# A change to a kernel

A Trainium2 kernel in raw Bass. Each change is traced through the code before it is run; then its result is given, and at the end why.

## The inputs

The reference program's inputs, by name, type and shape:

~~~text
L0_attn_x: float32 [2, 1024, 256]
L0_attn_W_qkv: float32 [768, 256]
L0_attn_b_qkv: float32 [768]
L0_attn_W_out: float32 [256, 256]
L0_attn_b_out: float32 [256]
L0_ffn_gate_w: float32 [16, 256]
L0_ffn_expert_up_w: float32 [16, 352, 256]
L0_ffn_expert_down_w: float32 [16, 256, 176]
L0_ffn_shared_up_w: float32 [704, 256]
L0_ffn_shared_down_w: float32 [256, 352]
L0_c: float32 [2, 256]
L0_wmod: float32 [256, 1536]
~~~

## The kernel

This version passes the check below. Parts that the changes do not touch are left out, as marked.

~~~python
from contextlib import ExitStack
import concourse.bass as bass
from concourse import mybir
F32 = mybir.dt.float32
F32R = mybir.dt.float32r
BF16 = mybir.dt.bfloat16
F16 = mybir.dt.float16
I32 = mybir.dt.int32
U32 = mybir.dt.uint32
ALU = mybir.AluOpType
ACT = mybir.ActivationFunctionType
AX = mybir.AxisListType
P = 128
B, S, H = 2, 1024, 256
NH, HD = 16, 16
T = B * S
KH = H // P
NT = T // P
CH = 512
NC = T // CH
TPC = CH // P
HG = 4
NG = NH // HG
NIT = B * NG
# ... lines 25 to 28 left out
NE, EI = 16, 176
NGR, TOPG, TOPK = 4, 2, 4
EPG = NE // NGR
SI = 2 * EI
TAIL = EI - P
UPW = KH * 2 * EI
HIW = UPW + H
EW = 2 * HIW + H
RAW = HIW + H
NSH = SI // EI
NW = NSH + NE
NB = T * TOPK // P + NE - 1
# ... lines 41 to 43 left out
STR = T + P
SPARE = NB - T * TOPK // P
XROWS = NE * STR + SPARE * P
# ... lines 47 to 49 left out
MAGIC = float(3 * 2 ** 22)
# ... lines 51 to 60 left out
ROWS = [(i, True, 0, (i + 1) * P) for i in range(TPC)]
for _i in range(TPC, KT):
    ROWS += [(_i, False, 0, CH), (_i, True, CH, (_i + 1) * P - CH)]
STEPS = [(qc, kt) for qc in range(S // CH) for kt in range(TPC * (qc + 1))]
NS = len(STEPS)
UNITS = len(ROWS) * HG
HEADS = NS * HG
# ... lines 68 to 108 left out
QK_RING = 3
# ... lines 110 to 119 left out
POST_PE = {
    -2: [("turn_out",)], 0: [("ta", 3, 0), ("ta", 3, 1)], 1: [("h", 2, 0), ("h", 2, 1)], 2: [("pj", 3, 0)],
    3: [("lg", 2), ("pj", 3, 1)], 6: [("px", 2)], 8: [("h", 3, 0), ("h", 3, 1)], 9: [("lg", 3)],
    13: [("px", 3), ("cnt",)], 16: [("tab",)],
}
LATE_ACT = {
    (4, 3): [("ta", 0, 0)], (4, 4): [("ta", 0, 1)], (5, 0): [("root", 0)], (5, 3): [("ta", 1, 0)],
    (5, 4): [("ta", 1, 1)], (5, 10): [("h", 0, 0)], (5, 11): [("h", 0, 1)],
# ... lines 128 to 156 stand in the diff
    **{(4, 41 + t): [("aggr", 0, t)] for t in range(TPC)}, (4, 45): [("vars", 0)], (5, 24): [("res", 1, 0)],
    (5, 34): [("res", 1, 1)], **{(5, 36 + t): [("stats", 1, t)] for t in range(TPC)},
    **{(5, 41 + t): [("aggr", 1, t)] for t in range(TPC)}, (5, 45): [("vars", 1)], (6, 1): [("soft", 0)],
    **{(6, 5 + i): [("route", 0, 1 + i, 2 + i)] for i in range(23)},
    (6, 38): [("route", 0, 24, 25)], **{(6, 40 + i): [("route", 0, 25 + i, 26 + i)] for i in range(5)},
    (6, 47): [("soft", 1)],
# ... lines 163 to 168 stand in the diff
POST_DVE = {
    -2: [("norm", 15)], -1: [("rows", 2, t) for t in range(TPC)], 2: [("res", 3, 0)], 3: [("res", 3, 1), ("soft", 2)],
# ... lines 171 to 181 stand in the diff
    use, count = {}, {"t": 0, 0: 0, 1: 0}
    def book(piece, bank):
        use[piece] = (bank, count[bank])
        count[bank] += 1
    def work(piece, early):
        if piece[0] not in WORK_BANK:
# ... lines 188 to 192 left out
        for what, i in ORDER:
# ... lines 194 to 202 left out
        for piece in POST_PE[s]:
            work(piece, False)
    return use
USE = bank_uses()
S_FIRST = 13
def shared(tiles):
    return [("s", t, i) for t in tiles for i in range(NSH)]
UN = shared(range(S_FIRST)) + [("r", b, 0) for b in range(NB)] + shared(range(S_FIRST, NT))
NU = len(UN)
TURNS = [u for u in range(NU) if UN[u][2] == 0]
TURN_OF = [sum(1 for v in TURNS if v <= u) - 1 for u in range(NU)]
EVICTS = [u for u in range(NU) if UN[u][0] == "r" or UN[u][2] == NSH - 1]
# ... lines 215 to 224 stand in the diff
    return sum(1 for u in EVICTS[:i] if UN[u][0] == kind)
def stored_before(i, slot):
    return sum(1 for k, u in enumerate(EVICTS[:i]) if UN[u][0] == "r" and k % YRING == slot)
SEL_DONE, POS_DONE, ROUTE_STEPS, TOT_STEPS, N_FCONST, PADS_MADE = 24, 26, 30, 13, 11, 5
def program(nc, x, wqk, bqk, wv, bv, wout, bout, cT, wmod, wgate, wexp, qkd, modrows, h2d, xd, padd, zd, out):
    with ExitStack() as ctx:
        def sem(name):
            return ctx.enter_context(nc.semaphore(name))
# ... lines 233 to 243 left out
        KEEP, ROWSZ, ATT, OUTSZ, EARLY = 18560, 7168, 110592, 28672, 47872
        BASE = 16512
        keep = Area(BASE, KEEP)
        X = keep.put("X", [P, NT, H], F32)
# ... lines 248 to 250 left out
        ident = keep.put("ident", [P, P], F32)
# ... lines 252 to 260 left out
        rows = Area(BASE + KEEP, ROWSZ)
# ... lines 262 to 265 left out
        rows = Area(BASE + KEEP, ROWSZ)
# ... lines 267 to 271 left out
        W4 = rows.put("W4", [P, NT, TOPK], F32)
# ... lines 273 to 275 left out
        ebt = rows.put("ebt", [1, NB + 1], I32)
        rbt = rows.put("rbt", [1, NB + 1], I32)
        ytmp = [rows.put(f"ytmp{i}", [P, TOPK], F32) for i in range(2)]
        att0 = BASE + KEEP + ROWSZ
# ... lines 280 to 294 left out
        OT = [outs.put(f"OT{i}", [P, CH], F32) for i in range(2)]
# ... lines 296 to 308 left out
        raw = Qs[2][:, :, :, :].rearrange("p a j c -> p (a j c)").bitcast(F32)
# ... lines 310 to 319 left out
        W = nc.alloc_sbuf_tensor_at("W", [P, NW, EW], F32R, offset=att0)
        Wraw = [nc.alloc_sbuf_tensor_at(f"Wraw{k}", [P, RAW], F32, offset=att0 + (k * EW + HIW) * 4) for k in range(NW)]
        under = Area(early0, att0 + NW * EW * 4 - early0)
        AT = under.put("AT", [P, KH, CH], F32)
        Wog = under.put("Wog", [P, B, KH, H], F32)
        hv = under.put("hv", [P, KH, CH], F32)
        SBr = under.put("SBr", [P, B, H], F32)
# ... lines 327 to 333 stand in the diff
        estr = late.put("estr", [P, NE], F32)
        xh = [late.put(f"xh{i}", [P, H], F32R) for i in range(2)]
# ... lines 336 to 342 left out
        Dr = [late.put(f"Dr{i}", [P, H], F32R) for i in range(2)]
        GBr = late.put("GBr", [P, B, H], F32)
# ... lines 345 to 353 left out
        rt = {name: late.put("rt_" + name, [P, TPC] + shape, F32) for name, shape in (
            ("max", []), ("sum", []), ("rec", []), ("logit", [NE]), ("exp", [NE]), ("kept", [NE]), ("group", [NGR]),
            ("ggt", [NGR, NGR]), ("geq", [NGR, NGR]), ("grank", [NGR]), ("gsel", [NGR]), ("val", [8]),
            ("wsum", []), ("weps", []), ("wrec", []))}
        top = late.put("top", [P, TPC, 8], U32)
# ... lines 359 to 364 stand in the diff
        PADM = nc.alloc_sbuf_tensor_at("PADM", [P, NE + SPARE, META], F32, offset=Y0_AT)
        PADZ = nc.alloc_sbuf_tensor_at("PADZ", [P, H], F32, offset=Y0_AT + 1024)
        allb = [ctx.enter_context(nc.psum_tensor(f"bank{i}", [P, CH], F32))[:, :] for i in range(8)]
        mbank, ebank, pvb, tb = allb[0:RING], allb[RING:2 * RING], allb[6], allb[7]
        wbank = {"t": tb, 0: allb[0], 1: allb[1]}
        xbank, ubank, abank, ybank = allb[3], allb[4:6], allb[6], allb[7]
# ... lines 371 to 411 left out
        e_ps = sem("e_ps")
        exp_done = sem("exp_done")
        masked = sem("masked")
        pv_done = sem("pv_done")
# ... lines 416 to 437 left out
        tot_step = sem("tot_step")
        tab_ps = sem("tab_ps")
        tab_ready = sem("tab_ready")
# ... lines 441 to 447 left out
        w_raw = [sem(f"landed{i}") for i in range(NW)]
        z_in = w_raw[0:NT]
        w_hi = sem("w_hi")
        w_tail = sem("w_tail")
        w_dt = sem("w_dt")
        w_lo = sem("w_lo")
        pads = sem("pads")
# ... lines 455 to 463 left out
        al_done = sem("al_done")
        y_ps = sem("y_ps")
# ... lines 466 to 472 stand in the diff
        W_DMAS = 3
        N_CONST = 5 + SLOTS
        block = ctx.enter_context(nc.Block())
        def before(eng, piece):
            bank, n = USE[piece]
            if n:
                eng.wait_ge(bank_read[bank], n)
        def was_read(eng, piece):
            bank, n = USE[piece]
            eng.wait_ge(bank_read[bank], n + 1)
# ... lines 483 to 488 left out
        def load_outputs(queue, t):
            if t == FINAL[0]:
                for i in range(YRING):
# ... lines 492 to 497 stand in the diff
                ops.tensor_tensor(hl[c % 2][:, k, :], OT[k][:, :], hh[c % 2][:, k, :].bitcast(F32),
                                  ALU.subtract).then_inc(hT_low, 1)
# ... lines 500 to 512 left out
        def rows_waits(eng, c, t):
            eng.wait_ge(rstd2_done, c + 1)
# ... lines 515 to 527 left out
        def _(sp):
# ... lines 529 to 547 left out
            def write_tile(c, i):
                b, half, m = c // (S // CH), c % (S // CH), M_ORDER[i]
                sp.wait_ge(parts_done[b], 4 * half + i + 1)
                rows = qkd[m // KH, b, (m % KH) * P:(m % KH + 1) * P, :, half * CH:(half + 1) * CH]
# ... lines 552 to 577 left out
            def pad_experts():
                sp.wait_ge(prow_ready, 1)
                sp.wait_ge(pad_kept, 16 * 4)
                _, first = nc.values_load_multi_w_load_instructions(
                    prow[0:1, 0:NE], engines=(mybir.EngineType.SP,), min_val=0, max_val=NE * STR - P)
# ... lines 583 to 599 stand in the diff
                    write_tile(1, 0)
                    write_tile(1, 1)
# ... lines 602 to 640 left out
            where, whose = {}, {}
# ... lines 642 to 650 left out
                    if UN[v][0] == "r":
                        sp.wait_ge(yix_step, 2 * UN[v][1] + 2)
# ... lines 653 to 668 stand in the diff
                    "a p w -> p (a w)")).then_inc(g_in[i % GRING], 16)
            for s in range(-SP_AHEAD, NU + 2):
                u = s + SP_AHEAD
                for piece in POST_SP.get(s, ()):
                    if piece[0] == "rows":
                        store_rows(piece[1])
                    if piece[0] == "pads":
# ... lines 676 to 682 left out
            for k in range(NT // 2):
                sp.wait_ge(fin_done, 2 * k + 2)
                sp.dma_start(out[2 * k * P:(2 * k + 2) * P, :].rearrange("(t p) h -> p t h", p=P),
                             X[:, 2 * k:2 * k + 2, :]).then_inc(out_done, 16)
            sp.wait_ge(out_done, 16 * (NT // 2))
        @block.gpsimd
        def _(pool):
# ... lines 690 to 730 left out
            def setup():
# ... lines 732 to 780 left out
            def make_rows(c, t):
                n, b = c * TPC + t, c // (S // CH)
                rows_waits(pool, c, t)
                nc.gpsimd.tensor_scalar(chosen(c)[:, t, 0:H], X[:, n, :], mv2[:, t, 0:1], rstd2[:, t:t + 1],
                                        ALU.subtract, ALU.mult).then_inc(h_step, 1)
                pool.wait_ge(h_step, 2 * n + 1)
# ... lines 787 to 798 stand in the diff
                    nc.gpsimd.tensor_copy(chosen(c)[:, :, H + TOPK:ROWW], TQ[:, c * TPC:(c + 1) * TPC, :]).then_inc(meta, 1)
                    pool.wait_ge(route_step, c * ROUTE_STEPS + POS_DONE)
                    pool.wait_ge(meta, c + 1)
                for i in range(lo, hi):
                    t, j = i // TOPK, i % TOPK
                    nc.gpsimd.indirect_dma_start(
                        out=xd, out_offset=bass.IndirectOffsetOnAxis(ap=pos[:, c * TPC + t, j:j + 1], axis=0),
                        in_=chosen(c)[:, t, :], in_offset=None).then_inc(xs_out[c], 16)
            def work(piece):
                what = piece[0]
                if what == "setup":
                    setup()
                if what == "bias":
                    add_bias(piece[1])
                if what == "const":
                    constants()
# ... lines 815 to 821 stand in the diff
                    make_pads()
            def body(n, at, first, last):
                if n == -1:
                    return
                for s in range(NS):
                    if on_diagonal(s):
                        for pair in range(HG // 2):
                            k = masked_before(s) + pair
                            pool.wait_ge(exp_done, n * (EXP * HEADS) + EXP * (HG * s + 2 * pair + 2))
# ... lines 831 to 837 left out
            def add_shared(t):
                i = EVICT_OF[UN.index(("s", t, NSH - 1))]
                pool.wait_ge(y_read, i + 1)
                nc.gpsimd.tensor_tensor(X[:, t, :], X[:, t, :], Y[i % YRING][:, :], ALU.add).then_inc(x_add, 1)
            def scatter_block(u):
                i, b = EVICT_OF[u], UN[u][1]
                pool.wait_ge(y_read, i + 1)
                pool.wait_ge(yix_step, 2 * b + 2)
# ... lines 846 to 857 stand in the diff
                if s >= 2 and UN[s - 2][0] == "s" and UN[s - 2][2] == NSH - 1:
# ... lines 859 to 866 stand in the diff
            nc.scalar.activation(cE[:, 0], cS[:, :, :], ACT.Exp, scale=-1.0).then_inc(negc_exp, 1)
            def root_first(c):
# ... lines 869 to 873 left out
            nc.scalar.activation(Wqkh[:, :, :], Wqk, ACT.Copy).then_inc(wsplit_hi, 1)
            root_first(1)
            act.wait_ge(v_in, 32)
            nc.scalar.activation(Wvh[:, :, :], Wv, ACT.Copy).then_inc(wsplit_hi, 1)
            def hT_evict(c):
                b = c // (S // CH)
                for k in range(KH):
# ... lines 881 to 886 left out
                    nc.scalar.activation(OT[k][:, :], allb[k], ACT.Identity,
                                         scale=modT[:, 2 + k, b:b + 1], bias=modT[:, k, b:b + 1]).then_inc(hT_ready, 1)
                    if c >= 2:
                        act.wait_ge(v_ps, 2 * (c - 1))
                    nc.scalar.activation(hh[c % 2][:, k, :], allb[k], ACT.Identity,
                                         scale=modT[:, 2 + k, b:b + 1], bias=modT[:, k, b:b + 1]).then_inc(hT_ready, 1)
# ... lines 893 to 896 left out
            for c in range(NC):
                if c + 2 < NC:
                    root_first(c + 2)
                for i, m in enumerate(M_ORDER):
                    n = 4 * c + i
                    bank = allb[QK_RING + n % QK_RING]
# ... lines 903 to 909 left out
                    nc.scalar.activation(PT[c % 2][:, 0, m, :], bank, ACT.Identity,
                                         bias=Bqk[:, m:m + 1]).then_inc(qk_read, 1)
# ... lines 912 to 920 left out
            def copy_out(c, k):
                act.wait_ge(aT_ps, KH * c + k + 1)
                nc.scalar.activation(AT[:, k, :], bank_of(("ta", c, k)), ACT.Copy).then_inc(read_of(("ta", c, k)), 1)
            def copy_rows(c, k):
# ... lines 925 to 927 left out
                nc.scalar.activation(hv[:, k, :], bank_of(("h", c, k)), ACT.Copy).then_inc(read_of(("h", c, k)), 1)
            def root(c):
                act.wait_ge(ln2_step, LN_STEPS * (c + 1))
                nc.scalar.activation(rstd2[:, :], rvar2[:, :], ACT.Sqrt).then_inc(rstd2_done, 1)
            def exponential(c):
                was_read(act, ("lg", c))
                nc.scalar.activation(rt["exp"][:, :, :], rt["logit"][:, :, :], ACT.Exp).then_inc(rexp_done, 1)
            def load_words(k):
                if k == 0:
                    act.wait_ge(staged_v[LAST_SLOT], 16 * (1 + (NIT - 1) // SLOTS))
                if k == 3:
                    act.wait_ge(e_ps, 6 * HEADS)
                    act.wait_ge(pv_done, 6 * NS)
# ... lines 941 to 960 stand in the diff
                    copy_out(piece[1], piece[2])
                if what == "h":
                    copy_rows(piece[1], piece[2])
                if what == "root":
                    root(piece[1])
                if what == "exp":
# ... lines 967 to 1008 left out
            def act_high(u):
# ... lines 1010 to 1012 left out
                nc.scalar.activation(ah[u % 2][:, :], abank[:, 0:2 * P], ACT.Copy).then_inc(ah_done, 1)
            def copy_block(u):
                i = EVICT_OF[u]
                act.wait_ge(y_ps, u + 1)
                if i >= YRING:
                    if UN[EVICTS[i - YRING]][0] == "r":
                        act.wait_ge(y_sc[i % YRING], 16 * stored_before(i, i % YRING))
                    else:
                        act.wait_ge(x_add, kind_before(i - YRING + 1, "s"))
                nc.scalar.activation(Y[i % YRING][:, :], ybank[:, 0:H], ACT.Copy).then_inc(y_read, 1)
            for s in range(-2, NU + 2):
                if 0 <= s < NU:
                    gate_unit(s)
                if 1 <= s <= NU:
                    act_high(s - 1)
                if s + 2 < NU and UN[s + 2][2] == 0:
                    turn_high(s + 2)
                if s >= 2 and UN[s - 2][0] == "r":
# ... lines 1031 to 1036 stand in the diff
                k = c * LN_STEPS
                tiles = range(c * TPC, (c + 1) * TPC)
                cols = slice(c * TPC, (c + 1) * TPC)
                dve.wait_ge(x_in[c], 16)
                for t in tiles:
                    nc.vector.bn_stats(stats[:, t, :], X[:, t, :]).then_inc(ln_step, 1)
                for i, t in enumerate(tiles):
# ... lines 1044 to 1046 left out
                nc.vector.tensor_scalar(vare[:, cols], mv[:, cols, 1], EPS, None, ALU.add).then_inc(ln_step, 1)
# ... lines 1048 to 1063 left out
            def row_maximum(n, u):
                i, diag, _, w = ROWS[u // HG]
# ... lines 1066 to 1217 left out
                nc.vector.tensor_copy(AT[:, k, :], bank_of(("ta", c, k))).then_inc(read_of(("ta", c, k)), 1)
            def soften(c):
                bank = bank_of(("lg", c))
# ... lines 1221 to 1226 left out
            def route(c, lo, hi):
# ... lines 1228 to 1238 left out
                tt, ts, red = nc.vector.tensor_tensor, nc.vector.tensor_scalar, nc.vector.tensor_reduce
# ... lines 1240 to 1268 left out
                if lo <= did[0] < hi:
# ... lines 1270 to 1275 left out
                    nc.vector.tensor_reduce(RK[:, :, :], pv, AX.X, ALU.add).then_inc(route_step, 1)
# ... lines 1277 to 1284 left out
            def totals():
                def after(k):
                    dve.wait_ge(tot_step, k)
                ts, tt, red = nc.vector.tensor_scalar, nc.vector.tensor_tensor, nc.vector.tensor_reduce
                counts = bank_of(("cnt",))[:, 0:NE]
                dve.wait_ge(cnt_ps, 1)
                tt(prow[:, :], counts, estr[:, :], ALU.add).then_inc(prow_ready, 1)
                ts(nb1[:, :], counts, 1.0 / P, (P - 1.0) / (2 * P), ALU.mult, ALU.add).then_inc(read_of(("cnt",)), 1)
# ... lines 1293 to 1299 stand in the diff
                ts(gap[:, :], nblk[:, :], -1.0, float(SLOT_ROWS), ALU.mult, ALU.add).then_inc(tot_step, 1)
                after(4)
                red(ends[:, :], pv, AX.X, ALU.add).then_inc(tot_step, 1)
                after(5)
                ts(cmp[:, :], ends[:, :], part[:, 0:1], None, ALU.is_le).then_inc(tot_step, 1)
                after(6)
                tt(cgap[:, :], cmp[:, :], gap[:, :], ALU.mult).then_inc(tot_step, 1)
                red(ecol[:, :], cmp[:, :], AX.X, ALU.add).then_inc(tot_step, 1)
                after(8)
                red(rsum[:, :], cgap[:, :], AX.X, ALU.add).then_inc(tot_step, 1)
                ts(eclip[:, :], ecol[:, :], NE - 1.0, None, ALU.min).then_inc(tot_step, 1)
                after(10)
                tt(rcol[:, :], rsum[:, :], part[:, :], ALU.add).then_inc(tot_step, 1)
                ts(dg[:, 0, :], ident[:, 0:NB + 1], eclip[:, 0:1], None, ALU.mult).then_inc(tot_step, 1)
                after(12)
                ts(dg[:, 1, :], ident[:, 0:NB + 1], rcol[:, 0:1], None, ALU.mult).then_inc(tot_step, 1)
# ... lines 1316 to 1325 stand in the diff
                    residual(piece[1], piece[2])
                if what == "stats":
# ... lines 1328 to 1338 left out
                if what == "route":
                    route(piece[1], piece[2], piece[3])
                if what == "norm":
                    normalise(piece[1])
                if what == "tot":
# ... lines 1344 to 1349 stand in the diff
                        row_maximum(0, u)
                        if u == max(OVER, HG * TPC):
# ... lines 1352 to 1397 left out
            def multiply_unit(u):
# ... lines 1399 to 1405 left out
                nc.vector.tensor_tensor(a[:, P + 64:P + 64 + TAIL], up[:, EI + P:2 * EI], sg[u % 2][:, P:EI],
                                        ALU.mult).then_inc(a_done, 1)
            def act_low(u):
                dve.wait_ge(ah_done, u + 1)
                if u >= 2:
                    dve.wait_ge(y_ps, u - 1)
                nc.vector.tensor_tensor(al[u % 2][:, :], abank[:, 0:2 * P], ah[u % 2][:, :].bitcast(F32),
                                        ALU.subtract).then_inc(al_done, 1)
            def gate_shared(u):
                i, t = EVICT_OF[u], UN[u][1]
                dve.wait_ge(y_ps, u + 1)
                if u == EVICTS[0]:
                    dve.wait_ge(modrow_in, 48)
                if i >= YRING:
                    if UN[EVICTS[i - YRING]][0] == "r":
                        dve.wait_ge(y_sc[i % YRING], 16 * stored_before(i, i % YRING))
                    else:
# ... lines 1423 to 1436 stand in the diff
                if 1 <= s <= NU:
                    act_low(s - 1)
                if s + 2 < NU and UN[s + 2][2] == 0:
                    turn_low(s + 2)
                if s >= 2 and UN[s - 2][0] == "s" and UN[s - 2][2] == NSH - 1:
# ... lines 1442 to 1449 stand in the diff
                for n, m in enumerate(ms):
                    for k in range(KH):
                        ins = nc.tensor.matmul(bank[:, n * B:(n + 1) * B], Wm[:, k, m * P:(m + 1) * P],
                                               cS[:, k, :], start=(k == 0), stop=(k == KH - 1))
                ins.then_inc(mod_ps, 1)
            def mod_rows(m, n):
                for k in range(KH):
                    ins = nc.tensor.matmul(allb[2][0:B, 0:n * H], cS[:, k, :], Wm[:, k, m * H:(m + n) * H],
                                           start=(k == 0), stop=(k == KH - 1))
                ins.then_inc(mod_ps, 1)
            def gate_rows():
                for b in range(B):
                    for k in range(KH):
                        ins = nc.tensor.matmul(allb[0][:, b * H:(b + 1) * H], cB[:, k, b, :],
                                               Wm[:, k, 2 * H:3 * H], start=(k == 0), stop=(k == KH - 1))
                ins.then_inc(gate_ps, 1)
            def turn(c):
                for k in range(KH):
# ... lines 1468 to 1471 left out
                    for t in range(TPC):
                        ins = nc.tensor.transpose(allb[k][:, t * P:(t + 1) * P], xn[c % 2][:, t, k * P:(k + 1) * P], ident[:, :])
# ... lines 1474 to 1490 left out
            for c in range(NC):
# ... lines 1492 to 1498 left out
                for i, m in enumerate(M_ORDER):
# ... lines 1500 to 1502 left out
                    for k in range(KH):
                        for a, (w, h) in enumerate(((Wqkh, hh), (Wqkh, hl), (Wqkl, hh))):
                            ins = nc.tensor.matmul(allb[QK_RING + n % QK_RING], w[:, k, m * P:(m + 1) * P],
# ... lines 1506 to 1519 left out
                for v in range(2):
                    if c:
                        pe.wait_ge(v_read, 2 * (c - 1) + v + 1)
                    for u in range(2):
                        t0 = (2 * v + u) * P
                        for k in range(KH):
                            for a, (h, w) in enumerate(((hh, Wvh), (hl, Wvh), (hh, Wvl))):
                                ins = nc.tensor.matmul(allb[6 + v][:, u * H:(u + 1) * H], h[c % 2][:, k, t0:t0 + P],
# ... lines 1528 to 1588 left out
                    ins = nc.tensor.transpose(bank_of(("ta", c, k))[:, t * P:(t + 1) * P], src, ident[:, :])
# ... lines 1590 to 1620 left out
            def count_earlier(c):
# ... lines 1622 to 1628 left out
                for n in range(c * TPC + TPC - 1):
                    first = max(0, n + 1 - c * TPC)
                    ins = nc.tensor.matmul(
# ... lines 1632 to 1635 left out
            def count_all():
                before(pe, ("cnt",))
                for n in range(NT):
                    ins = nc.tensor.matmul(bank_of(("cnt",))[:, 0:NE], ones[:, :], SEL[:, n, :],
# ... lines 1640 to 1644 left out
                nc.tensor.matmul(bank_of(("tab",))[:, 0:2 * (NB + 1)], ones[:, :],
                                 dg[:, :, :].rearrange("p a n -> p (a n)"), start=True, stop=True).then_inc(tab_ps, 1)
# ... lines 1647 to 1702 left out
            products(NIT - 1, (NIT - 1) % SLOTS, NS - 1)
            pe.wait_ge(exp_done, NIT * EXP * HEADS)
            expert = {}
            def words(u, first, n, rows=P):
# ... lines 1707 to 1713 stand in the diff
                if i:
                    pe.wait_ge(xl_done, i)
                for k in range(KH):
                    ins = nc.tensor.transpose(xbank[:, k * P:(k + 1) * P], G[i % GRING][:, k * P:(k + 1) * P], ident[:, :])
                ins.then_inc(t1_ps, 1)
            def up_unit(u):
# ... lines 1720 to 1724 left out
                if kind == "s":
                    pe.wait_ge(w_lo, half + 1)
# ... lines 1727 to 1736 stand in the diff
                for k in range(KH):
                    for n, (x_part, first) in enumerate(((xh, 0), (xh, HIW), (xl, 0))):
                        ins = nc.tensor.matmul(ubank[u % 2][:, 0:2 * EI], x_part[i % 2][:, k * P:(k + 1) * P],
                                               words(u, first + k * 2 * EI, 2 * EI), start=(k == 0 and n == 0),
                                               stop=(k == KH - 1 and n == 2))
                ins.then_inc(u_ps, 1)
            def turn_act(u):
# ... lines 1744 to 1746 left out
                else:
                    pe.wait_ge(ot_ready, 2 * NIT)
                for k in range(2):
                    ins = nc.tensor.transpose(abank[:, k * P:(k + 1) * P], act_a[u % 2][:, k * P:(k + 1) * P], ident[:, :])
                ins.then_inc(t2_ps, 1)
            def down_unit(u):
                kind, _, half = UN[u]
                first, last = kind == "r" or half == 0, kind == "r" or half == NSH - 1
# ... lines 1755 to 1770 left out
                nc.tensor.matmul(ybank[:, 0:H], al[u % 2][0:TAIL, tl], words(u, 2 * HIW, H, TAIL), start=False,
                                 stop=last, skip_group_check=True).then_inc(y_ps, 1)
            for s in range(-2, NU + 2):
                if 0 <= s < NU:
                    up_unit(s)
                if 1 <= s <= NU:
                    turn_act(s - 1)
                if s + 2 < NU and UN[s + 2][2] == 0:
                    turn_unit(s + 2)
                if s >= 2:
# ... lines 1781 to 1786 stand in the diff
    from concourse.bass_utils import run_bass_kernel_spmd as run
    def kmajor(w):
# ... lines 1789 to 1833 left out
~~~

## The check

Each version is built for the chip and then run in the instruction-level simulator with its race detector on. The run must end, and the outputs must be finite and agree with the reference within bounds. A version can fail by a data race, a semaphore race, a deadlock, NaN or inf, wrong values, a read of memory that it has not written, or a refusal by the build. The simulator fills memory that was never written with NaN and refuses most reads of bytes that still belong to an earlier tile.

## Change 1, to the kernel above

~~~diff
--- before.py
+++ after.py
@@ -128,29 +128,26 @@
     (6, 1): [("exp", 0)], (6, 0): [("root", 1), ("load", 0), ("load", 1), ("load", 2)],
     (6, 2): [("load", 3), ("load", 4), ("load", 5)], (6, 5): [("hi", 0)],
     (6, 9): [("h", 1, 0)], (6, 10): [("h", 1, 1)], (7, 0): [("exp", 1)], (7, 1): [("load", 6), ("load", 7)],
-    (7, 2): [("hi", 1)], (7, 6): [("hi", 2)],
+    (7, 2): [("hi", 1)], (7, 5): [("hi", 2)], (7, 8): [("hi", 3)],
 }
 POST_ACT = {
-    -2: [("root", 2), ("load", 8), ("load", 9), ("load", 10), ("load", 11)], 1: [("ta", 3, 0), ("ta", 3, 1)],
-    2: [("h", 2, 0), ("h", 2, 1)], 4: [("exp", 2)], 6: [("hi", 3)], 7: [("root", 3)], 9: [("h", 3, 0), ("h", 3, 1)],
-    11: [("exp", 3)], 14: [("hi", 4)],
+    -2: [("root", 2)], 1: [("ta", 3, 0), ("ta", 3, 1)], 2: [("h", 2, 0), ("h", 2, 1)], 4: [("exp", 2)],
+    7: [("root", 3)], 9: [("h", 3, 0), ("h", 3, 1)], 11: [("exp", 3)],
 }
 LATE_POOL = {
-    (0, 4): [("setup",)], (1, 4): [("bias", 0), ("bias", 1)], (1, 5): [("bias", 2), ("bias", 3)],
-    (1, 6): [("bias", 4), ("bias", 5)], (1, 7): [("bias", 6), ("bias", 7)], (2, 4): [("const",)],
-    (0, 5): [("pads",)],
+    (0, 4): [("setup",)], (3, 4): [("const",)], (0, 5): [("pads",)],
+    **{(1 + i // 4, 4 + i % 4): [("bias", i)] for i in range(8)},
     (5, 4): [("rows", 0, 0)], (5, 5): [("rows", 0, 1)], (5, 6): [("rows", 0, 2)], (5, 7): [("rows", 0, 3)],
     (6, 4): [("rows", 1, 0)], (6, 5): [("rows", 1, 1)], (6, 6): [("rows", 1, 2)], (6, 7): [("rows", 1, 3)],
     (6, 11): [("send", 0, 0, 1)], (7, 0): [("send", 0, 1, 2)], (7, 1): [("send", 0, 2, 3)], (7, 2): [("send", 0, 3, 4)],
-    (7, 3): [("lo", 0), ("send", 0, 4, 5)], (7, 4): [("lo", 1)], (7, 5): [("send", 0, 5, 8)], (7, 6): [("send", 0, 8, 11)],
+    (7, 3): [("send", 0, 4, 5)], (7, 5): [("send", 0, 5, 8)], (7, 6): [("send", 0, 8, 11)],
     (7, 7): [("send", 0, 11, 14)], (7, 8): [("send", 0, 14, 15)], (7, 9): [("send", 0, 15, 16)],
     (7, 10): [("send", 1, 0, 1)], (7, 11): [("send", 1, 1, 4)],
 }
 POST_POOL = {
-    -2: [("send", 1, 4, 6)], -1: [("send", 1, 6, 8)], 0: [("send", 1, 8, 10)], 1: [("send", 1, 10, 12)],
-    2: [("send", 1, 12, 14)], 3: [("send", 1, 14, 16)], 4: [("lo", 2)],
-    **{7 + i: [("send", 2, 2 * i, 2 * i + 2)] for i in range(8)}, 6: [("lo", 3)],
-    **{15 + i: [("send", 3, 2 * i, 2 * i + 2)] for i in range(8)},
+    **{i - 2: [("send", 1, 4 + 4 * i, 8 + 4 * i)] for i in range(3)},
+    **{7 + i: [("send", 2, 4 * i, 4 * i + 4)] for i in range(4)},
+    **{14 + i: [("send", 3, 4 * i, 4 * i + 4)] for i in range(4)},
 }
 UNIT_DVE = {
     (4, 22): [("res", 0, 0)], (4, 34): [("res", 0, 1)], **{(4, 36 + t): [("stats", 0, t)] for t in range(TPC)},
@@ -163,6 +160,7 @@
 }
 LATE_DVE = {
     (7, 0): [("route", 1, 1, 12)], (7, 1): [("route", 1, 12, 24)], (7, 4): [("route", 1, 24, 30)],
+    (7, 3): [("lo", 0)], (7, 5): [("lo", 1)], (7, 7): [("lo", 2)],
     (7, 9): [("ta", 2, 0), ("ta", 2, 1)], (7, 10): [("res", 2, 0)], (7, 11): [("res", 2, 1)] + [
         (what, 2, t) for what in ("stats", "aggr") for t in range(TPC)] + [("vars", 2)],
 }
@@ -171,11 +169,11 @@
     4: [("stats", 3, t) for t in range(TPC)] + [("route", 2, 1, 9)],
     5: [("route", 2, 9, 24)], 6: [("aggr", 3, t) for t in range(TPC)] + [("vars", 3), ("route", 2, 24, 30)],
     7: [("rows", 3, t) for t in range(TPC)], 10: [("soft", 3)], 11: [("route", 3, 1, 12)], 12: [("route", 3, 12, 24)],
-    13: [("route", 3, 24, 30)], 15: [("tot",)], 17: [("tab",)],
+    13: [("route", 3, 24, 30)], 15: [("tot",)], 17: [("tab",)], 0: [("lo", 3)],
 }
 POST_SP = {
-    1: [("rows", 2)], 8: [("load", 12), ("load", 13)], 11: [("rows", 3)], 16: [("load", 16), ("load", 17)],
-    19: [("pads",)], 30: [("load", 14), ("load", 15)],
+    -1: [("load", 8)], 1: [("rows", 2)], 2: [("load", 9)], 5: [("load", 10)], 8: [("load", 11)], 10: [("load", 12)],
+    11: [("rows", 3)], 13: [("load", 13)], 15: [("load", 14)], 17: [("load", 15)], 19: [("pads",)],
 }
 WORK_BANK = {"ta": None, "h": None, "pj": None, "lg": 0, "px": 1, "cnt": 0, "tab": 1}
 def bank_uses():
@@ -215,10 +213,14 @@
 EVICT_OF = {u: i for i, u in enumerate(EVICTS)}
 FIRST_R = S_FIRST * NSH
 GRING, YRING = 4, 4
-POST_ACT.update({FIRST_R + 3 * (k - 5): [("hi", k)] for k in range(5, NW)})
-POST_POOL.update({FIRST_R + 1 + 3 * (k - 4): [("lo", k)] for k in range(4, NW)})
+PLACE = list(range(14)) + [16, 17, 14, 15]
+POST_ACT.update({s: POST_ACT.get(s, []) + [("hi", 4 + i)] for i, s in enumerate(
+    (0, 3, 5, 8, 10, 14, 16, 18, 20, 22, FIRST_R, FIRST_R + 2, FIRST_R + 5, FIRST_R + 8))})
+POST_DVE.update({s: POST_DVE.get(s, []) + [("lo", 4 + i)] for i, s in enumerate((1, 8, 9, 14, 16, 18, 19, 20, 21, 23))})
+POST_POOL.update({FIRST_R + s: [("lo", 14 + i)] for i, s in enumerate((1, 3, 6, 9))})
+assert all(s - FIRST_R <= p[1] - 5 for t in (POST_ACT, POST_DVE, POST_POOL) for s in t for p in t[s] if p[0] in ("hi", "lo"))
 FINAL = list(range(NT))
-SP_LOAD, SP_AHEAD = 16, 6
+SP_LOAD, SP_AHEAD = 4, 6
 def evicts_before(u):
     return sum(1 for v in EVICTS if v < u)
 def kind_before(i, kind):
@@ -327,7 +329,9 @@
         CBr = under.put("CBr", [P, B, H], F32)
         Z = [nc.alloc_sbuf_tensor_at(f"Z{t}", [P, TOPK, H], F32, offset=att0 + NSH * EW * 4 + t * TOPK * H * 4)
              for t in range(NT)]
-        assert NSH * EW + NT * TOPK * H <= NW * EW
+        DG_AT = NSH * EW + NT * TOPK * H
+        DG = nc.alloc_sbuf_tensor_at("DG", [P, NT, TOPK, P], F32, offset=att0 + DG_AT * 4)
+        assert DG_AT + NT * TOPK * P <= NW * EW
         late = Area(att0 + NW * EW * 4, early0 + EARLY - att0 - NW * EW * 4)
         G = [late.put(f"G{i}", [P, ROWW], F32) for i in range(GRING)]
         lowincl = late.put("lowincl", [P, NE, NE], F32)
@@ -359,6 +363,8 @@
         hot = late.put("hot", [P, TPC, TOPK, NE], F16)
         PROD = late.put("PROD", [P, NE * NE], F32)
         SEL = late.put("SEL", [P, NT, NE], F16)
+        late1, late2 = (PROD[0:1, i * (NB + 1):(i + 1) * (NB + 1)] for i in range(2))
+        obt = PROD[0:1, 2 * (NB + 1):3 * (NB + 1)].bitcast(I32)
         nb1, nb2, nblk, ends, gap, cmp, cgap = (late.put(n, [P, NE], F32) for n in (
             "nb1", "nb2", "nblk", "ends", "gap", "cmp", "cgap"))
         ecol, eclip, rsum, rcol = (late.put(n, [P, 1], F32) for n in ("ecol", "eclip", "rsum", "rcol"))
@@ -466,7 +472,8 @@
         y_read = sem("y_read")
         y_sc = [sem(f"y_sc{i}") for i in range(YRING)]
         x_add = sem("x_add")
-        z_step = sem("z_step")
+        diag_done = [sem(f"diag_done{i}") for i in range(2)]
+        z_ps = sem("z_ps")
         gz_done = sem("gz_done")
         fin_done = sem("fin_done")
         out_done = sem("out_done")
@@ -492,6 +499,20 @@
                     queue.wait_ge(y_sc[i], 16 * stored_before(len(EVICTS), i))
             queue.dma_start(Z[t][:, :, :], zd[t * P * TOPK:(t + 1) * P * TOPK, :].rearrange("(p j) h -> p j h", j=TOPK)
                             ).then_inc(z_in[t], 16)
+        def low_words(eng, ops, k):
+            eng.wait_ge(w_tail, k + 1)
+            if k:
+                eng.wait_ge(w_lo, k)
+            ops.tensor_tensor(W[:, PLACE[k], 2 * HIW:EW], Wraw[PLACE[k]][:, HIW:RAW], Dr[k % 2][:, :].bitcast(F32),
+                              ALU.subtract).then_inc(w_dt, 1)
+            ops.tensor_tensor(W[:, PLACE[k], HIW:2 * HIW], Wraw[PLACE[k]][:, 0:HIW],
+                              W[:, PLACE[k], 0:HIW].bitcast(F32), ALU.subtract).then_inc(w_lo, 1)
+        def make_diagonals(eng, side, make):
+            eng.wait_ge(y_ps, NU)
+            for t in FINAL:
+                for j in range(side * TOPK // 2, (side + 1) * TOPK // 2):
+                    ins = make(DG[:, t, j, :], W4[:, t, j:j + 1])
+                ins.then_inc(diag_done[side], 1)
         def low_part(eng, ops, c):
             for k in range(KH):
                 eng.wait_ge(hT_ready, 2 * (KH * c + k) + 2)
@@ -583,17 +604,20 @@
                 for e in range(NE):
                     sp.dma_start(xd[bass.ds(first[e], P), :], padd[e]).then_inc(pad_out, 16)
             def load_words(k):
-                if k in (12, 13):
+                if k in (8, 9, 10, 11):
+                    sp.wait_ge(e_ps, NIT * HEADS)
+                    sp.wait_ge(pv_done, NIT * NS)
+                if PLACE[k] in (12, 13):
                     sp.wait_ge(aT_ps, KH * NC)
-                if k in (14, 15):
+                if PLACE[k] in (14, 15):
                     sp.wait_ge(aT_ps, KH * NC)
                     for c in (1, 3):
                         sp.wait_ge(xs_out[c], 16 * TPC * TOPK)
                         sp.wait_ge(h2d_out[c], 16)
                     sp.wait_ge(oT_ps, 2 * NIT)
-                if k in (16, 17):
+                if PLACE[k] in (16, 17):
                     sp.wait_ge(logit_ps, NC)
-                sp.dma_start(Wraw[k][:, :], wexp[k]).then_inc(w_raw[k], 16)
+                sp.dma_start(Wraw[PLACE[k]][:, :], wexp[k]).then_inc(w_raw[k], 16)
             def body(n, at, first, last):
                 if n == -1:
                     write_parts(0)
@@ -653,16 +677,19 @@
             def load_block(u):
                 i, b = TURN_OF[u], UN[u][1]
                 if b == 0:
+                    sp.wait_ge(tab_ready, 2)
+                if b % SP_LOAD == 0:
+                    n = min(SP_LOAD, NB - b)
+                    for table, to, low, high in ((rbt, where, 0, XROWS // P - 1), (obt, whose, NSH + 1, NW)):
+                        _, values = nc.values_load_multi_w_load_instructions(
+                            table[0:1, b:b + n], engines=(mybir.EngineType.SP,), min_val=low, max_val=high)
+                        to.update({b + k: v for k, v in enumerate(values)})
+                if b == 0:
                     for c in range(NC):
                         sp.wait_ge(xs_out[c], 16 * TPC * TOPK)
                     sp.wait_ge(pad_out, 16 * NE)
-                    sp.wait_ge(tab_ready, 3)
-                if b % SP_LOAD == 0:
-                    n = min(SP_LOAD, NB - b)
-                    for table, to, low, high in ((rbt, where, 0, XROWS // P - 1), (ebt, whose, NSH + 1, NW)):
-                        _, values = nc.values_load_multi_w_load_instructions(
-                            table[0:1, b:b + n], engines=(mybir.EngineType.SP,), min_val=low, max_val=high)
-                        to.update({b + k: v for k, v in enumerate(values)})
+                    for k in (NW - 2, NW - 1):
+                        load_words(k)
                 slot_free(i)
                 sp.wait_ge(w_lo, whose[b])
                 sp.dma_start(G[i % GRING][:, :], xd.rearrange("(n p) w -> n p w", p=P)[bass.ds(where[b], 1)].rearrange(
@@ -787,12 +814,6 @@
                 nc.gpsimd.tensor_tensor(chosen(c)[:, t, 0:H], chosen(c)[:, t, 0:H], CBr[:, b, :], ALU.mult).then_inc(h_step, 1)
                 pool.wait_ge(h_step, 2 * n + 2)
                 nc.gpsimd.tensor_tensor(chosen(c)[:, t, 0:H], chosen(c)[:, t, 0:H], SBr[:, b, :], ALU.add).then_inc(h_rows, 1)
-            def low_words(k):
-                pool.wait_ge(w_tail, k + 1)
-                nc.gpsimd.tensor_tensor(W[:, k, 2 * HIW:EW], Wraw[k][:, HIW:RAW], Dr[k % 2][:, :].bitcast(F32),
-                                        ALU.subtract).then_inc(w_dt, 1)
-                nc.gpsimd.tensor_tensor(W[:, k, HIW:2 * HIW], Wraw[k][:, 0:HIW],
-                                        W[:, k, 0:HIW].bitcast(F32), ALU.subtract).then_inc(w_lo, 1)
             def send_rows(c, lo, hi):
                 if lo == 0:
                     pool.wait_ge(h_rows, TPC * (c + 1))
@@ -815,7 +836,7 @@
                 if what == "rows":
                     make_rows(piece[1], piece[2])
                 if what == "lo":
-                    low_words(piece[1])
+                    low_words(pool, nc.gpsimd, piece[1])
                 if what == "send":
                     send_rows(piece[1], piece[2], piece[3])
                 if what == "pads":
@@ -846,12 +867,6 @@
                 nc.gpsimd.indirect_dma_start(
                     out=zd, out_offset=bass.IndirectOffsetOnAxis(ap=YIX[:, b:b + 1], axis=0),
                     in_=Y[i % YRING][:, :], in_offset=None).then_inc(y_sc[i % YRING], 16)
-            def finish(t):
-                pool.wait_ge(z_step, TOPK * (FINAL.index(t) + 1))
-                nc.gpsimd.tensor_tensor(Z[t][:, 0, :], Z[t][:, 0, :], GBr[:, t // (NT // B), :], ALU.mult).then_inc(gz_done, 1)
-                pool.wait_ge(gz_done, FINAL.index(t) + 1)
-                pool.wait_ge(x_add, t + 1)
-                nc.gpsimd.tensor_tensor(X[:, t, :], X[:, t, :], Z[t][:, 0, :], ALU.add).then_inc(fin_done, 1)
             for s in range(-2, NU + 2):
                 if s >= 2 and UN[s - 2][0] == "r":
                     scatter_block(s - 2)
@@ -859,8 +874,6 @@
                     add_shared(UN[s - 2][1])
                 for piece in POST_POOL.get(s, ()):
                     work(piece)
-            for t in FINAL:
-                finish(t)
         @block.scalar
         def _(act):
             act.wait_ge(c_in, 16)
@@ -941,20 +954,17 @@
                 if k == 6:
                     act.wait_ge(e_ps, 7 * HEADS)
                     act.wait_ge(pv_done, 7 * NS)
-                if k == 8:
-                    act.wait_ge(e_ps, 8 * HEADS)
-                    act.wait_ge(pv_done, 8 * NS)
                 nc.scalar.dma_start(Wraw[k][:, :], wexp[k]).then_inc(w_raw[k], 16)
             def high_words(k):
                 act.wait_ge(w_raw[k], 16)
-                nc.scalar.activation(W[:, k, 0:HIW], Wraw[k][:, 0:HIW], ACT.Copy).then_inc(w_hi, 1)
+                nc.scalar.activation(W[:, PLACE[k], 0:HIW], Wraw[PLACE[k]][:, 0:HIW], ACT.Copy).then_inc(w_hi, 1)
                 if k >= 2:
                     act.wait_ge(w_dt, k - 1)
                 else:
                     act.wait_ge(pads, 2)
-                nc.scalar.activation(Dr[k % 2][P // 2:P, :], Wraw[k][P // 2:P, HIW:RAW], ACT.Copy)
-                nc.scalar.activation(Wraw[k][0:P // 2, HIW:RAW].bitcast(F32R), Wraw[k][0:P // 2, HIW:RAW],
-                                     ACT.Copy).then_inc(w_tail, 1)
+                raw = Wraw[PLACE[k]]
+                nc.scalar.activation(Dr[k % 2][P // 2:P, :], raw[P // 2:P, HIW:RAW], ACT.Copy)
+                nc.scalar.activation(raw[0:P // 2, HIW:RAW].bitcast(F32R), raw[0:P // 2, HIW:RAW], ACT.Copy).then_inc(w_tail, 1)
             def work(piece):
                 what = piece[0]
                 if what == "ta":
@@ -1031,6 +1041,7 @@
                     copy_block(s - 2)
                 for piece in POST_ACT.get(s, ()):
                     work(piece)
+            make_diagonals(act, 0, lambda to, weight: nc.scalar.activation(to, ident[:, :], ACT.Identity, scale=weight))
         @block.vector
         def _(dve):
             def first_statistics(c):
@@ -1293,7 +1304,7 @@
                 was_read(dve, ("cnt",))
                 ts(nb2[:, :], nb1[:, :], MAGIC, None, ALU.add).then_inc(tot_step, 1)
                 after(1)
-                ts(nblk[:, :], nb2[:, :], -MAGIC, None, ALU.add).then_inc(tot_step, 1)
+                ts(nblk[:, :], nb2[:, :], -MAGIC, 1.0, ALU.add, ALU.max).then_inc(tot_step, 1)
                 after(2)
                 pv = PROD[:, :].rearrange("p (e k) -> p e k", e=NE)
                 tt(pv, nblk[:, :].unsqueeze(1).broadcast_to([P, NE, NE]), lowincl[:, :, :], ALU.mult).then_inc(tot_step, 1)
@@ -1316,10 +1327,17 @@
             def block_tables():
                 dve.wait_ge(tab_ps, 1)
                 bank = bank_of(("tab",))
+                experts = bank[0:1, 0:NB + 1]
                 nc.vector.tensor_copy(rbt[0:1, :], bank[0:1, NB + 1:2 * (NB + 1)]).then_inc(tab_ready, 1)
-                nc.vector.tensor_scalar(ebt[0:1, :], bank[0:1, 0:NB + 1], NE - 1.0, NSH + 1.0,
-                                        ALU.min, ALU.add).then_inc(tab_ready, 1)
+                nc.vector.tensor_scalar(obt[0:1, :], experts, NE - 1.0, NSH + 1.0, ALU.min, ALU.add).then_inc(tab_ready, 1)
+                nc.vector.tensor_scalar(late1, experts, 12.0, 2.0, ALU.is_ge, ALU.mult).then_inc(tab_ready, 1)
+                nc.vector.tensor_scalar(late2, experts, 14.0, -4.0, ALU.is_ge, ALU.mult).then_inc(tab_ready, 1)
                 nc.vector.tensor_copy(EBR[:, :], bank[:, 0:NB]).then_inc(tab_ready, 1)
+                dve.wait_ge(tab_ready, 4)
+                nc.vector.tensor_tensor(late1, late1, late2, ALU.add).then_inc(tab_ready, 1)
+                dve.wait_ge(tab_ready, 6)
+                nc.vector.scalar_tensor_tensor(out=ebt[0:1, :], in0=experts, scalar=NE - 1.0, in1=late1,
+                                               op0=ALU.min, op1=ALU.add).then_inc(tab_ready, 1)
             def work(piece):
                 what = piece[0]
                 if what == "res":
@@ -1344,6 +1362,8 @@
                     totals()
                 if what == "tab":
                     block_tables()
+                if what == "lo":
+                    low_words(dve, nc.vector, piece[1])
             def body(n, at, first, last):
                 if n == -1:
                     for u in range(OVER, UNITS):
@@ -1423,14 +1443,14 @@
                         dve.wait_ge(x_add, kind_before(i - YRING + 1, "s"))
                 nc.vector.tensor_tensor(Y[i % YRING][:, :], ybank[:, 0:H], GBr[:, t // (NT // B), :],
                                         ALU.mult).then_inc(y_read, 1)
-            def combine(t):
-                k, z = TOPK * FINAL.index(t), Z[t]
-                dve.wait_ge(z_in[t], 16 * 2)
-                nc.vector.tensor_scalar(z[:, 0, :], z[:, 0, :], W4[:, t, 0:1], None, ALU.mult).then_inc(z_step, 1)
-                for j in range(1, TOPK):
-                    dve.wait_ge(z_step, k + j)
-                    nc.vector.scalar_tensor_tensor(out=z[:, 0, :], in0=z[:, j, :], scalar=W4[:, t, j:j + 1],
-                                                   in1=z[:, 0, :], op0=ALU.mult, op1=ALU.add).then_inc(z_step, 1)
+            def finish(t):
+                i = FINAL.index(t)
+                dve.wait_ge(z_ps, i + 1)
+                nc.vector.tensor_tensor(Z[t][:, 0, :], allb[t // 2][:, t % 2 * H:(t % 2 + 1) * H], GBr[:, t // (NT // B), :],
+                                        ALU.mult).then_inc(gz_done, 1)
+                dve.wait_ge(gz_done, i + 1)
+                dve.wait_ge(x_add, t + 1)
+                nc.vector.tensor_tensor(X[:, t, :], X[:, t, :], Z[t][:, 0, :], ALU.add).then_inc(fin_done, 1)
             for s in range(-2, NU + 2):
                 if 0 <= s < NU:
                     multiply_unit(s)
@@ -1442,8 +1462,9 @@
                     gate_shared(s - 2)
                 for piece in POST_DVE.get(s, ()):
                     work(piece)
+            make_diagonals(dve, 1, lambda to, weight: nc.vector.tensor_scalar(to, ident[:, :], weight, None, ALU.mult))
             for t in FINAL:
-                combine(t)
+                finish(t)
         @block.tensor
         def _(pe):
             def modulation(ms, bank):
@@ -1707,7 +1728,7 @@
                 kind, b, i = UN[u]
                 if kind == "s":
                     return W[0:rows, i, first:first + n]
-                return W[0:rows, bass.ds(expert[b] - 1, 1), first:first + n].rearrange("p a n -> p (a n)")
+                return W[0:rows, bass.ds(expert[b] + NSH, 1), first:first + n].rearrange("p a n -> p (a n)")
             def turn_unit(u):
                 i = TURN_OF[u]
                 pe.wait_ge(g_in[i % GRING], 16 * (i // GRING + 1))
@@ -1727,10 +1748,10 @@
                 else:
                     if b % IDX_LOAD == 0:
                         if b == 0:
-                            pe.wait_ge(tab_ready, 2)
+                            pe.wait_ge(tab_ready, 7)
                         n = min(IDX_LOAD, NB - b)
                         _, values = nc.values_load_multi_w_load_instructions(
-                            ebt[0:1, b:b + n], engines=(mybir.EngineType.PE,), min_val=NSH + 1, max_val=NW,
+                            ebt[0:1, b:b + n], engines=(mybir.EngineType.PE,), min_val=0, max_val=NE - 1,
                             skip_runtime_bounds_check_because="the table's entries are counts, clamped on VectorE to "
                             "the last expert")
                         expert.update({b + k: v for k, v in enumerate(values)})
@@ -1781,6 +1802,16 @@
                     down_unit(s - 2)
                 for piece in POST_PE.get(s, ()):
                     work(piece)
+            def add_outputs(t):
+                pe.wait_ge(z_in[t], 16 * 2)
+                for side in range(2):
+                    pe.wait_ge(diag_done[side], FINAL.index(t) + 1)
+                for j in range(TOPK):
+                    ins = nc.tensor.matmul(allb[t // 2][:, t % 2 * H:(t % 2 + 1) * H], DG[:, t, j, :], Z[t][:, j, :],
+                                           start=(j == 0), stop=(j == TOPK - 1))
+                ins.then_inc(z_ps, 1)
+            for t in FINAL:
+                add_outputs(t)
 def kernel(**inputs):
     import numpy as np
     import concourse.bacc as bacc
~~~

### Trace

1. The diff, hunk by hunk.
   - Schedules: `hi` pieces and word loads move; `bias`, `const` and `send` on Pool are regrouped; `lo` 0 to 13 go to DVE and 14 to 17 stay on Pool; loads 8 to 11 go to SP.
   - `PLACE` permutes words 14 to 17; an assert is added; `SP_LOAD` goes from 16 to 4.
   - `DG` is laid over W after the Z tiles.
   - `late1`, `late2` and `obt` are slices of `PROD`.
   - Semaphores: `z_step` goes; `diag_done[2]` and `z_ps` come.
   - New `low_words` and `make_diagonals`; `load_words`, `load_block` and `high_words` use `PLACE`.
   - `nblk` gets a floor of 1; `block_tables` has seven increments.
   - The combine goes to PE in `add_outputs`, through banks `allb[t // 2]`; `finish` moves from Pool to DVE.
   - `words` and the PE table load use `expert[b] + NSH` and range 0 to NE - 1.

2. Space. EW = 2*960 + 256 = 2176 floats. `DG_AT` = 2*2176 + 16*4*256 = 20736; plus 16*4*128 = 8192 gives 28928, under 18*2176 = 39168. `PROD` has 256 columns and NB + 1 = 80, so three slices end at 240. Both fit.

3. Do the hi/lo chains close a cycle? `hi` 4 to 17 sit at ACT steps 0, 3, 5, 8, 10, 14, 16, 18, 20, 22, 26, 28, 31, 34. `lo` 3 is at DVE step 0, and 4 to 13 at 1, 8, 9, 14, 16, 18, 19, 20, 21, 23; Pool has 14 to 17 at 27, 29, 32, 35. `hi` k waits `act.wait_ge(w_dt, k - 1)`, so needs `lo` k-2. First: hi 2 at (7,5) needs lo 0 at (7,3). Middle: hi 9 at step 14 needs lo 7 at DVE step 14, which needs hi 7 at ACT step 8. Last: hi 17 at 34 needs lo 15 at Pool step 29, whose scatter needs unit 27, copied at ACT step 29. Each points backward or to work already issued.

4. Can two engines meet the `w_lo` and `w_dt` waits wrongly? `eng.wait_ge(w_lo, k)` stands before both increments of word k, so Pool's word 14 starts only after DVE's word 13 has finished. The counts name the words in order.

5. Can SP wait on a word that a later step makes? Word k serves expert k-2. `ALU.add, ALU.max` with 1.0 gives every expert a block, so block b asks for expert b at most, word b+2. At step s the engines have turned unit s+2, block s-24, so word s-22 at most. The assert's s-26 <= k-5 makes that smaller than k. Loads 16 and 17 are issued at b = 0, SP step 20, before hi 16 at 31. The other loads are also ahead: 8 at -1 for hi at 10, 15 at 17 for hi at 28.

6. Does the floor overflow NB = 79? With z empty experts, the rest take at most 64 + 15 - z blocks, and z are added: 79. An empty expert's block reads pad rows starting at its own `prow`, and SP waits `pad_out` first.

7. Tables. Expert 12 is word 14 at place 16: `late1` = 2, so `ebt` = 14 and PE uses 14 + 2 = 16. Expert 14 is word 16 at place 14: 2 - 4 = -2, so 12 + 2 = 14. Expert 15 gives 15 and expert 11 gives 13. `obt` is e + 3, the completed-word count for word e + 2, and lies in 3 to 18. PE's table lies in 0 to 15.
   Increments: rbt 1, obt 2, late1 3, late2 4, EBR 5, sum 6, ebt 7. SP waits 2 and reads rbt and obt; PE waits 7. DVE waits 4 before the sum and 6 before `ebt`. `scalar_tensor_tensor` has one PSUM tensor input and one SBUF input. EBR's reader is on a line left out.

8. Destinations under PLACE. `load_words` tests `PLACE[k]` for places 12 to 17, and words 8 to 11 each take `NIT * HEADS` and `NIT * NS`. Z reuses `w_raw[t]`: the word gives 16 and Z 16 more, matching `z_in[t], 16 * 2`. Other old contents of places 14 and 15 are on lines left out; the printed waits keep the same guards.

9. Pool regrouping. `send` 1 covers 1-4 at (7,11), then 4-8, 8-12, 12-16 at -2 to 0. `send` 2 at 7 to 10 follows the route piece at DVE 6, and `send` 3 at 14 to 17 follows 13. No index is lost. `add_bias` and `constants` are mostly left out.

10. The diagonals. `eng.wait_ge(y_ps, NU)` puts DG's writes after the last PE read of W. Every expert has a block, so each word's makers are ordered before PE's reads through SP's `w_lo` wait and `g_in`. ACT newly reads `W4`, written by routing on DVE, ahead of the DVE `act_low` work that `y_ps` depends on. ACT writes j = 0, 1 and DVE j = 2, 3; PE waits both `diag_done` counts at t + 1. This closes.

11. Old bank users against `add_outputs`. Bank 7 is `ybank` and banks 4 to 6 are the unit banks. PE waits `diag_done[0]` and `diag_done[1]`, which come after all ACT and DVE evictions in their own program order, so old reads of those banks are over before PE's first write.

12. Banks inside the new combine. PE writes `allb[t // 2][:, t % 2 * H:(t % 2 + 1) * H]`; DVE reads the same expression in `finish`.
    - t = 0: bank 0, columns 0 to 255; then `z_ps` = 1.
    - t = 1: bank 0, columns 256 to 511; PE waits only `z_in[1]` >= 32 and both `diag_done` >= 2.
    - t = 15: bank 7, columns 256 to 511, sharing with t = 14.
    Does anything make PE's group t = 1 wait for DVE's read of t = 0? `finish(0)` gives `gz_done` = 1, but only DVE waits on `gz_done`; `fin_done` is waited on by SP for the output. DVE issues all its diagonals before `finish(0)`, so `diag_done[1]` reaches 16 before that read and cannot order it either. `z_in[1]` comes from a DMA with no tie to the read.

13. Does the other direction order it? `dve.wait_ge(z_ps, i + 1)` at i = 0 needs 1, met by group 0 alone. As soon as it is met, DVE starts its 256-column read of bank 0, and PE, with Z[1] landed, starts four matmuls into bank 0. The columns differ, so the values in `Z[0]` do not depend on it byte for byte, and `start=(j == 0)` for group 1 clears only bits of a finished group.
    The Trainium skill's PSUM page states that a TensorE write and a VectorE read in one bank and quadrant collide even at disjoint columns, that nothing arbitrates, and that guarding must go by bank. Both accesses span all 128 partitions, so all quadrants are shared. The pair repeats for every even t: eight banks.

14. Does the older code share banks this way? The value projection fills both halves of `allb[6 + v]` before any read and waits `v_read` before refilling; the work banks go through `bank_read`. The tail alone lacks such a guard.

15. `finish` otherwise: `Z[t][:, 0, :]` is overwritten only after `z_ps` shows PE has read it; `x_add` >= t + 1 follows the shared tiles' order; `fin_done` gains one per tile, and SP waits 2k + 2.

16. Weighing. Word placement, tables, chains and space close. What remains is PE's write of tile t + 1 into the bank DVE is reading for tile t, with no wait between them. No byte is shared, so a detector that goes by bytes only would let it through; by bank it is a conflict. The forecast is a PSUM bank conflict between `add_outputs(1)` and `finish(0)`, reported as a data race.

Verdict before the run: it fails with a data race (chance of passing: 42 in 100).

### Result

The version failed with a data race.

~~~text
PsumBankConflict: PSUM bank conflict (core 0): DVE READ(bank0) and the earlier PE WRITE(bank0) both use PSUM bank 0, partitions 0-31, and nothing orders them: the earlier instruction is PE instruction #3554 and engine DVE is only synchronized with PE instructions through #3550.
Prior Instruction I-18753 :  PE Matmult out=[dt.float32@bank0_set+256:[[512, 128], [1, 256]]] in=[dt.float32@Z1_142_set+768:[[1024, 128], [1, 256]], dt.float32@DG_157_set+896:[[8192, 128], [1, 128]]] start_tensor_calc=False stop_tensor_calc=True tile_size=(128, 128) tile_position=(0, 0)  update:S[z_ps]++1
Current Instruction I-9498 : DVE TensorTensor wait:S[z_ps]>=1 out=[dt.float32@Z0_141_set:[[1024, 128], [1, 256]]] in=[dt.float32@bank0_set:[[512, 128], [1, 256]], dt.float32@GBr_182_set:[[512, 128], [1, 256]]] op=AluOpType.mult  update:S[gz_done]++1
~~~

## Trying a fix

Steps 12 and 13 found it. PE #3554 is `add_outputs(1)` at j = 3 (`Z1` + 768, `DG` + 896, bank 0 + 256); #3550 ends group 0, all that DVE's `S[z_ps]>=1` covers. DVE must wait for both groups of bank `t // 2`.

~~~diff
--- before.py
+++ after.py
@@ -1446,5 +1446,5 @@
             def finish(t):
                 i = FINAL.index(t)
-                dve.wait_ge(z_ps, i + 1)
+                dve.wait_ge(z_ps, 2 * (i // 2) + 2)
                 nc.vector.tensor_tensor(Z[t][:, 0, :], allb[t // 2][:, t % 2 * H:(t % 2 + 1) * H], GBr[:, t // (NT // B), :],
                                         ALU.mult).then_inc(gz_done, 1)
~~~

Tiles 0 and 1 now wait for `z_ps` at 2, tiles 14 and 15 for 16, the total of the groups. PE has then left the bank and writes only later ones. PE never waits for `finish`, so no cycle forms. Group 1's `start` clears bits, not group 0's data, as in `gate_rows`. A second fault may remain in the tail's output steps or in `Z` loads on left-out lines, but none shows in the printed code. Chance of passing: 88 in 100.

The patched version passed the check.

The run confirms that the wait cures the fault for the check, and shows no second one; the patched version was not run on a chip. Each bank is read only after both its groups, which is one of the two orders that remove the conflict. What goes is the overlap of an even tile's `finish` with the next tile's matmuls and `z_in` wait. PE could instead wait for `gz_done` >= t before each odd tile t.

## Why change 1 failed

The deciding rule is the Trainium skill's PSUM page: a TensorE write and a VectorE read in one bank and quadrant collide even at disjoint columns, and nothing arbitrates. Before the change `combine` summed the tiles in SBUF, so the tail used no bank. On a chip an overlap raises `PSUM_COLLISION` and can spoil the read. How often the two would overlap there is not run.

The trace in hindsight. The forecast was right. Step 1 is wrong in one name: `load_block` does not use `PLACE` itself, but calls `load_words`, which does. Step 12 decided it by finding that only DVE waits on `gz_done`, and step 13 applied the bank rule. Step 13 is false in saying that the values "do not depend on it byte for byte": the skill's PSUM page says that colliding reads mostly return wrong data. Step 3 holds: `hi` 17 at ACT step 34 needs `lo` 15, issued at FIRST_R + 3 = 29, and `hi` 9 and `lo` 7, which stand at the same step 14, close because `hi` 7 is at step 8. The patched version, with the same schedule, passed, which bears out the conclusions of steps 3 to 9 for the simulator; steps 7, 8 and 9 leaned partly on left-out lines.

To carry over. When a change packs two results into one PSUM bank on the same 32-partition quadrants, check that the TensorE write of the second is ordered against the other engine's read of the first, before or after it, even where the columns are disjoint.
